# Splitting the Scalar queue's per-row fetches of source features into two batches around the first-layer activation and input copy of each group step

A Trainium2 kernel in raw Bass, reviewed for correctness before it was run.

## The reference

~~~python
import numpy as np
import jax
import jax.numpy as jnp
def _softmax(x, axis=-1):
    return jax.nn.softmax(x, axis=axis)
def _gelu(x):
    return jax.nn.gelu(x, approximate=True)
def _silu(x):
    return jax.nn.silu(x)
def _sigmoid(x):
    return jax.nn.sigmoid(x)
def _layernorm(x, axis=-1, eps=1e-05):
    m = jnp.mean(x, axis=axis, keepdims=True)
    v = jnp.var(x, axis=axis, keepdims=True)
    return (x - m) / jnp.sqrt(v + eps)
def _scatter_add(tgt, idx, src, axis=0):
    return tgt.at[idx].add(src)
def _segment_sum(src, seg, n):
    return jax.ops.segment_sum(src, seg, n)
kernel_name = 'mk_gnn_resnorm_d1_gnn_r8_304728'
def setup_inputs(seed: int=0):
    np.random.seed(seed)
    _w = jnp.asarray
    def _rec_inputs():
        import jax
        import jax.numpy as jnp
        _gk = jax.random.key(seed)
        x = -0.000202 + 1 * jax.random.normal(jax.random.fold_in(_gk, 1), (12500, 64), jnp.float32)
        src = jax.random.randint(jax.random.fold_in(_gk, 2), (400000,), 0, 12500, jnp.int32)
        dst = jax.random.randint(jax.random.fold_in(_gk, 3), (400000,), 0, 12500, jnp.int32)
        _o = jnp.argsort(dst, stable=True)
        src = src[_o]
        dst = dst[_o]
        edge_attr_16 = 0.000196303 + 1.00016 * jax.random.normal(jax.random.fold_in(_gk, 11), (400000, 16), jnp.float32)
        return (x, src, dst, edge_attr_16)
    x, src, dst, edge_attr_16 = _rec_inputs()
    def _L0_gnn_setup():
        import jax, jax.numpy as jnp
        import numpy as np
        N_NODES = 12500
        N_EDGES = 200000
        HIDDEN = 64
        EDGE_DIM = 16
        key = jax.random.key(seed)
        ks = jax.random.split(key, 9)
        x = jax.random.normal(ks[0], (N_NODES, HIDDEN), dtype=jnp.float32)
        edge_index = jax.random.randint(ks[1], (2, N_EDGES), 0, N_NODES, dtype=jnp.int32)
        edge_attr = jax.random.normal(ks[2], (N_EDGES, EDGE_DIM), dtype=jnp.float32)
        s1 = 1.0 / np.sqrt(HIDDEN * 2 + EDGE_DIM)
        s2 = 1.0 / np.sqrt(HIDDEN)
        s3 = 1.0 / np.sqrt(HIDDEN * 2)
        W1 = jax.random.uniform(ks[3], (HIDDEN * 2 + EDGE_DIM, HIDDEN), jnp.float32, -s1, s1)
        b1 = jax.random.uniform(ks[4], (HIDDEN,), jnp.float32, -s1, s1)
        W2 = jax.random.uniform(ks[5], (HIDDEN, HIDDEN), jnp.float32, -s2, s2)
        b2 = jax.random.uniform(ks[6], (HIDDEN,), jnp.float32, -s2, s2)
        W3 = jax.random.uniform(ks[7], (HIDDEN * 2, HIDDEN), jnp.float32, -s3, s3)
        b3 = jax.random.uniform(ks[8], (HIDDEN,), jnp.float32, -s3, s3)
        return {'x': x, 'edge_index': edge_index, 'edge_attr': edge_attr, 'W1': W1, 'b1': b1, 'W2': W2, 'b2': b2, 'W3': W3, 'b3': b3}
    _L0_gnn_all = _L0_gnn_setup()
    _L0_gnn_in = {k: v for k, v in _L0_gnn_all.items() if k in ('W1', 'b1', 'W2', 'b2', 'W3', 'b3')}
    del _L0_gnn_all
    return {'x': x, 'src': src, 'dst': dst, 'edge_attr_16': edge_attr_16, 'L0_gnn_W1': _L0_gnn_in['W1'], 'L0_gnn_b1': _L0_gnn_in['b1'], 'L0_gnn_W2': _L0_gnn_in['W2'], 'L0_gnn_b2': _L0_gnn_in['b2'], 'L0_gnn_W3': _L0_gnn_in['W3'], 'L0_gnn_b3': _L0_gnn_in['b3']}
def reference(x, src, dst, edge_attr_16, L0_gnn_W1, L0_gnn_b1, L0_gnn_W2, L0_gnn_b2, L0_gnn_W3, L0_gnn_b3):
    import jax
    import jax.numpy as jnp
    def _L0_gnn_ref(x, edge_index, edge_attr, W1, b1, W2, b2, W3, b3):
        import jax, jax.numpy as jnp
        import numpy as np
        N_NODES = 12500
        N_EDGES = 200000
        HIDDEN = 64
        EDGE_DIM = 16
        src, dst = (edge_index[0], edge_index[1])
        m_in = jnp.concatenate([x[src], x[dst], edge_attr], axis=-1)
        h = jax.nn.silu(m_in @ W1 + b1)
        messages = jax.nn.silu(h @ W2 + b2)
        agg = jax.ops.segment_sum(messages, dst, num_segments=x.shape[0])
        node_in = jnp.concatenate([x, agg], axis=-1)
        return jax.nn.silu(node_in @ W3 + b3)
    edge_index = jnp.stack([src, dst])
    x = _layernorm(x + _L0_gnn_ref(x, edge_index, edge_attr_16, L0_gnn_W1, L0_gnn_b1, L0_gnn_W2, L0_gnn_b2, L0_gnn_W3, L0_gnn_b3), axis=-1)
    return x
_drawn_inputs = setup_inputs
def setup_inputs(seed=0):
    import zlib
    import numpy as np
    out = dict(_drawn_inputs(seed))
    spreads = {}
    factors = {}
    for name, (base, spread) in spreads.items():
        noise = np.random.default_rng([zlib.crc32(name.encode()), seed]).standard_normal(out[name].shape)
        drawn = base * np.exp(spread * noise) if base else spread * noise
        out[name] = jnp.asarray(drawn.astype(out[name].dtype))
    for name, factor in factors.items():
        out[name] = (out[name] * factor).astype(out[name].dtype)
    return out
~~~

## The kernel before

This version passed the check below.

Parts that the change does not touch are left out, as marked.

~~~python
import concourse.bass as bass
import concourse.mybir as mybir
from contextlib import ExitStack
def gnn_layer(nc, x, src, dst, edge_attr, W1, b1, W2, b2, W3, b3, out):
    F32, I32, F32R = mybir.dt.float32, mybir.dt.int32, mybir.dt.float32r
    ALU, ACT, AX = mybir.AluOpType, mybir.ActivationFunctionType, mybir.AxisListType
    P = 128
    N, H = x.shape
    E, D = edge_attr.shape
    T = 8
    HT = T // 2
    G = P * T
    FULL = E // G
    TT = (E - FULL * G) // P
    assert 0 < TT < T and E == FULL * G + TT * P and 2 * H == P and T * D == P
    NG = FULL + 1
    WIN = P - H - D
    LASTW = N - WIN
    IOTA, KEYS = slice(WIN, 2 * WIN), slice(2 * WIN, 2 * WIN + P)
    UPD = slice(KEYS.stop, HT * P)
    OH, XS, EA = slice(0, WIN), slice(WIN, WIN + H), slice(WIN + H, P)
    NT = -(-N // P)
    NPAD = NT * P
    N0 = (NT - 1) * P
    NREM = N - N0
    EPS = 1e-5
    C = HT * P
    B = 24
    BODIES = FULL // B
    S = 12
    CH = 8
    RING = 3
    NW = 6
    LEAD = 4
    CHUNKS = FULL // CH
    assert B % S == 0 and B == CH * RING and B % NW == 0 and FULL - CHUNKS * CH < CH - 1 and FULL > BODIES * B
    LT = B * G * N // (E * P)
    LN = LT * P
    PER_GROUP = LN // B
    LOTS = BODIES - 1
    LAST_T = NT - LOTS * LT
    SETTLED = 4
    LOT_READ, LOT_SUM, LOT_SILU, LOT_MEAN, LOT_SQ, LOT_STD, LOT_NORM, LOT_STORE = 8, (9, 10), 12, 12, 13, 21, 22, 23
    LOT_LOAD = 2
    LH = LT // 2
    assert LN % B == 0 and LT % 2 == 0 and LAST_T == T and LT < T and SETTLED <= LOT_READ - 2
    QF = FULL // P
    QR = FULL - QF * P
    Q = QF + 1
    PER_BODY = 22
    PICKED = T - 1
    PARTS = 2
    ROW_SETS = 3
    HB = C // H
    ROUNDS = 2
    PICK_BANKS = 3
    PLACES = ROUNDS * HB
    SETS = -(-NT // PLACES)
    PIECES = [(r, c) for r in range(ROUNDS) for c in range(SETS) if c * PLACES + r * HB < NT]
    NP = len(PIECES)
    FIRST = 3
    ROW_MASK, PLACE_SHIFT = P - 1, (PLACES - 1).bit_length()
    PLACE_MASK = P * (PLACES - 1)
    SET_MASK = P * ((1 << (SETS - 1).bit_length()) - 1)
    assert 1 << PLACE_SHIFT == PLACES and (SET_MASK + P) * PLACES > NPAD and SETS * P <= 1024
    def spot(piece):
        return FIRST + piece * B // (PER_BODY * NP)
    def ended(n, r):
        return n * NP + max(j for j, (of, _) in enumerate(PIECES) if of == r)
    PICKS = 0
    while spot(ended(PICKS, ROUNDS - 1)) + LEAD + 1 < FULL:
        PICKS += 1
    BEGUN = [spot(n * NP) for n in range(PICKS)]
    TARGET = [spot(ended(n, ROUNDS - 1)) + LEAD + 1 for n in range(PICKS)]
    PICK_OF = {g: n for n, g in enumerate(TARGET)}
    assert len(set(BEGUN)) == len(PICK_OF) == PICKS and all(e - NP * (ROW_SETS - 1) < n * NP for n in range(PICKS)
                                                            for e in [ended(n, ROUNDS - 1)])
    KEYS_IN, ROWS_IN = ({b - back: n for n, b in enumerate(BEGUN)} for back in (2, 2))
    FIND_IN = {BEGUN[n] - 3: TARGET[n] // CH for n in range(PICKS) if n == 0 or TARGET[n - 1] // CH < TARGET[n] // CH}
    HALF_STEP = PER_BODY * NP // (2 * B)
    def read_in(n, r):
        e = ended(n, r)
        return spot(e) - (e < HALF_STEP or spot(e - HALF_STEP) < spot(e))
    READ_IN = {}
    for n in range(PICKS):
        for r in range(ROUNDS):
            READ_IN.setdefault(read_in(n, r), []).append((n, r))
    def ended_by(g, n, r):
        return spot(ended(n, r)) <= g
    def picked(g):
        return g in PICK_OF
    FETCH = range(S + 2, LEAD - 1, -1)
    ROWS = -(-P // len(FETCH))
    def fetched(g):
        return g % S == 0 and 2 * S <= g < FULL
    def fetched_tile(g):
        return T - 1 - picked(g)
    ROWS_OF = {g - S - 6: g for g in range(FULL) if fetched(g)}
    def tiles_of(g):
        return TT if g == FULL else T - picked(g) - fetched(g)
    def rows_landed(k, v):
        def upto(g):
            return sum(tiles_of(h) for h in range(g % S, g + 1, S))
        return 16 * upto(k * B + v)
    ctx = ExitStack()
    with ctx:
        def sb(name, shape, dt=F32):
            return ctx.enter_context(nc.sbuf_tensor(name, shape, dt))
        def pb(name, banks=()):
            return ctx.enter_context(nc.psum_tensor(name, [P, *banks, C], F32))
        def sem(name):
            return ctx.enter_context(nc.semaphore(name))
        node_d = nc.dram_tensor("node_terms", [NPAD, 2 * H], F32, kind="Internal").ap()
        sums = sb("sums", [P, NPAD])
        parts = sb("parts", [P, PARTS, NT, H], F32R)
        edge_in = sb("edge_in", [P, S, T, P])
        src_i = sb("src_i", [P, RING, CH, T], I32)
        dst_i = sb("dst_i", [P, RING, CH, T], I32)
        ea = sb("ea", [P, RING, CH, T * D])
        dst_g = sums[:, 0:Q * G].bitcast(I32).rearrange("p (q e) -> p q e", e=G)
        xs = sums[:, Q * G:Q * G + NT * H].rearrange("p (k f) -> p k f", f=H)
        changes = [sums[:, Q * G + NT * H + i * G:Q * G + NT * H + (i + 1) * G] for i in range(2)]
        assert (Q + 2) * G + NT * H <= NPAD
        X_AT, X_END = Q * G, Q * G + NT * H
        X_MID = (X_AT + X_END) // 2
        CHECKED = 5 + 3 * (Q + 1)
        CASTS = 12
        ident = sb("ident", [P, P])
        iota = sb("iota", [P, P])
        ones = sb("ones", [P, P])
        zero_col = sb("zero_col", [P, 1])
        w_in = sb("w_in", [P, NW, H])
        w_dst = sb("w_dst", [P, H])
        w_node = sb("w_node", [P, 2, 2, H])
        b_node = sb("b_node", [P, 2, H])
        w2_bd = sb("w2_bd", [P, P])
        w3a = sb("w3a", [P, H])
        b1_col = sb("b1_col", [P, 1])
        b2_rep = sb("b2_rep", [P, H])
        base_bc = sb("base_bc", [P, Q * P])
        row_i = sb("row_i", [1, 2, P], I32)
        base_i = sb("base_i", [1, Q * P], I32)
        no_node = sb("no_node", [P, T], I32)
        hi = sb("hi", [P, Q])
        lo = sb("lo", [P, Q])
        base_g = sb("base_g", [P, Q])
        base_diag = sb("base_diag", [P, Q, P])
        early = sb("early", [P, Q])
        outside = sb("outside", [P, 2])
        outside_all = sb("outside_all", [2, 1])
        flags_i = sb("flags_i", [2, 1], I32)
        tail_dst = sb("tail_dst", [P, TT], I32)
        tail_ends = sb("tail_ends", [P, TT])
        ends = sb("ends", [P, Q + 1])
        ends_all = sb("ends_all", [P, 1])
        key_of = sb("key_of", [P, SETS])
        place_of = sb("place_of", [P, PLACES])
        find_i = sb("find_i", [P, 3, CH], I32)
        find_key = sb("find_key", [P, 2, CH], F32R)
        find_place = sb("find_place", [P, CH])
        ident_r = sb("ident_r", [P, P], F32R)
        hot_place = [sb("hot_place0", [P, 2, CH, HB]), sb("hot_place1", [P, 2, CH, HB], I32)]
        kept = sb("kept", [P, HB, H])
        rows_T = sb("rows_T", [P, ROW_SETS, SETS, P], F32R)
        dst_rel = sb("dst_rel", [P, 2, CH, T])
        in_T = sb("in_T", [P, 2, C])
        h_T = sb("h_T", [P, C])
        msg = sb("msg", [P, HT, 2, H])
        beyond = sb("beyond", [P, 2, CH, T])
        every = sb("every", [P, H])
        pair = sb("pair", [P, 2, 2, H])
        lot_T = sb("lot_T", [P, LN])
        y = sb("y", [P, T, H])
        term = sb("term", [P, T, H])
        total = sb("total", [P, T])
        var = sb("var", [P, T])
        rstd = sb("rstd", [P, T])
        tables = sb("tables", [P, 1])
        done_mark = sb("done_mark", [1, 1])
        in_ps = pb("in_ps", (2,))
        z_ps = [pb("z_ps0"), pb("z_ps1")]
        z1_ps, z2_ps = z_ps
        agg_ps = pb("agg_ps")
        pick_ps = [pb(f"pick_ps{i}") for i in range(PICK_BANKS)]
        s_zeroed = sem("zeroed")
        s_ident = sem("ident_made")
        s_ones = sem("ones_made")
        s_const = sem("iotas_made")
        s_dst_g = sem("dst_g_loaded")
# ... lines 190 to 204 left out
        s_ea = [sem(f"ea_loaded{q}") for q in range(RING)]
        s_row_i = [sem(f"row_indices_loaded{j}") for j in range(2)]
        s_fetched = [[sem(f"rows_fetched{j}_{o}") for o in range(2)] for j in range(2)]
        s_tail = sem("tail_src_loaded")
# ... lines 209 to 264 left out
        ANY = 2
        SRC, DST = 0, 1
        REST = CHUNKS * CH
# ... lines 268 to 280 left out
        BANKS = [(k, min(k + HT, NT)) for k in range(0, NT, HT)]
# ... lines 282 to 299 left out
        def _(sp):
# ... lines 301 to 331 left out
            load_chunk(2, 2)
            for n, (a, b) in enumerate(BANKS):
                sp.wait_ge(s_nodec, n + 1)
                sp.dma_start(node_v[:, a:b, :],
# ... lines 336 to 350 left out
            def load_row_indices(g):
                j, _ = fetch_of(g)
                sp.dma_start(row_i[0:1, j, :], src_v[g:g + 1, :, fetched_tile(g)],
                             allow_slow_non_contiguous=True).then_inc(s_row_i[j], 16)
            def body(k, with_lot=True, last=False):
                for u in range(B):
                    sp.wait_ge(s_z1, done(k, u))
# ... lines 358 to 367 left out
                    if with_lot and u == LOT_STORE:
                        store_lot(k - 1, k - 1)
            def redo(first):
                with sp.Fori(0, LOTS) as b:
                    load_lot(b + first, b)
                    store_lot(b + first, b)
                sp.wait_ge(lots.out, 16 * (first + LOTS + 1))
            for n in range(2):
                sp.wait_ge(s_noded[n], 16 * len(BANKS[n::2]))
            with sp.If(general == 0):
                for g in range(NW):
                    load_window(g, g)
                body(0, with_lot=False)
                for k in range(1, BODIES - 1):
                    body(k)
                body(BODIES - 1, last=True)
                for g in range(BODIES * B + NW, NG):
                    sp.wait_ge(s_z1, g - NW + 1)
# ... lines 386 to 390 left out
            with sp.Else():
# ... lines 392 to 401 left out
                with sp.Fori(1, FULL) as g:
                    sp.wait_ge(a_added, g * NT)
                    sp.nop(nofuse=True)
                    load_any(g)
                sp.wait_ge(a_added, FULL * NT)
# ... lines 407 to 410 left out
                redo(0)
            first = LOTS * LT
            sp.dma_start(y[:, 0:LAST_T - 1, :], x[first * P:N0, :].rearrange("(k p) f -> p k f", p=P)).then_inc(final.x, 16)
            sp.dma_start(y[0:NREM, LAST_T - 1, :], x[N0:N, :]).then_inc(final.x, 16)
            sp.dma_start(term[:, :, :], node_v[:, first:NT, H:2 * H]).then_inc(final.term, 16)
            sp.wait_ge(final.norm, 1)
            sp.dma_start(out[first * P:N0, :].rearrange("(k p) f -> p k f", p=P), y[:, 0:LAST_T - 1, :]).then_inc(final.out, 16)
            sp.dma_start(out[N0:N, :], y[0:NREM, LAST_T - 1, :]).then_inc(final.out, 16)
            sp.wait_ge(final.out, 32)
        @block.gpsimd
        def _(pool):
# ... lines 422 to 425 left out
            nc.gpsimd.iota(iota[:], pattern=[[1, P]], base=0, channel_multiplier=0,
                           allow_small_or_imprecise_dtypes=True).then_inc(s_const, 1)
            nc.gpsimd.iota(early[:], pattern=[[P * PER_GROUP, Q]], base=-PER_GROUP * SETTLED, channel_multiplier=PER_GROUP,
                           allow_small_or_imprecise_dtypes=True).then_inc(s_const, 1)
            nc.gpsimd.iota(key_of[:], pattern=[[P, SETS]], base=0, channel_multiplier=1,
                           allow_small_or_imprecise_dtypes=True).then_inc(s_const, 1)
            nc.gpsimd.iota(place_of[:], pattern=[[P, PLACES]], base=0, channel_multiplier=0,
                           allow_small_or_imprecise_dtypes=True).then_inc(s_const, 1)
            def gather(indices, to_slot, tiles, arrived):
                for t in range(tiles):
                    pool.indirect_dma_start(
                        out=edge_in[:, to_slot, t, XS], out_offset=None, in_=x[:, :],
                        in_offset=bass.IndirectOffsetOnAxis(ap=indices[:, t:t + 1], axis=0),
                    ).then_inc(arrived, 16)
            def fill(k, v, tiles):
                q, column_of = ring(v)
                if column_of == 0:
                    pool.wait_ge(s_src[q], loaded(k, v))
                    pool.nop(nofuse=True)
                gather(src_i[:, q, column_of, :], v % S, tiles, s_xg[v % S])
            for g in range(S):
                fill(0, g, tiles_of(g))
            pool.wait_ge(s_flag, 1)
            general = pool.value_load(flags_i[0:1, 0:1], min_val=0, max_val=1)
            with pool.If(general == 0):
                def refill(k, v, tiles):
                    pool.wait_ge(s_in_T, done(k, v - S))
                    pool.nop(nofuse=True)
                    fill(k, v, tiles)
                for g in range(S, FULL):
                    refill(0, g, tiles_of(g))
                pool.wait_ge(s_in_T, FULL - S + 1)
                pool.wait_ge(s_tail, 16)
                gather(src_i[:, ring(FULL)[0], FULL % CH, :], FULL % S, TT, s_xg[FULL % S])
            with pool.Else():
                def gather_both(tiles):
                    gather(src_i[:, 0, 0, :], SRC, tiles, a_gath[SRC])
                    gather(dst_i[:, 0, 0, :], DST, tiles, a_gath[DST])
                with pool.Fori(0, FULL) as g:
                    pool.wait_ge(a_load, g * 48 + 48)
                    pool.nop(nofuse=True)
                    gather_both(T)
                pool.wait_ge(a_load, FULL * 48 + 48)
                gather_both(TT)
        @block.scalar
        def _(act):
            act.wait_ge(s_zeroed, 2)
            loads = [(w_in[XS, w, :], W1[0:H, :]) for w in range(NW)]
            loads += [(w_in[EA, w, :], W1[2 * H:2 * H + D, :]) for w in range(NW)]
            loads += [(w_dst[XS, :], W1[H:2 * H, :])]
            for a in range(2):
                half = slice(a * H, a * H + H)
                loads += [(w_node[half, a, 0, :], W1[H:2 * H, :]), (w_node[half, a, 1, :], W3[0:H, :]),
                          (w3a[half, :], W3[H:2 * H, :]), (w2_bd[half, half], W2), (b1_col[half, :], column(b1))]
            loads += [(b2_rep[:, :], row(b2).to_broadcast([P, H])), (b_node[:, 1, :], row(b3).to_broadcast([P, H]))]
            assert len(loads) == n_weights
            for to, of in loads:
                act.dma_start(to, of).then_inc(s_w, 16)
            nc.scalar.activation(tables[:, :], zero_col[:, :], ACT.Silu, bias=zero_col[:, :])
            def cast(n):
                a, b = BANKS[n]
                nc.scalar.copy(parts[:, 0, a:b, :], xs[:, a:b, :]).then_inc(s_cast, 1)
            act.wait_ge(s_x, 16 * 2)
            for n in range(CASTS):
                cast(n)
            for n, (a, b) in enumerate(BANKS):
                act.wait_ge(s_xT, n + 1)
                if n >= 2:
                    act.wait_ge(s_node, n - 1)
                nc.scalar.copy(in_T[:, n % 2, 0:(b - a) * H], in_ps[:, n % 2, 0:(b - a) * H]).then_inc(s_xTc, 1)
                if n + CASTS < len(BANKS):
                    cast(n + CASTS)
                elif n == len(BANKS) - CASTS:
                    act.wait_ge(s_chk, CHECKED)
                    nc.scalar.copy(sums[:, 0:X_AT], zero_col[:, :].to_broadcast([P, X_AT]))
                elif n == len(BANKS) - CASTS + 4:
                    nc.scalar.copy(sums[:, X_END:NPAD], zero_col[:, :].to_broadcast([P, NPAD - X_END])).then_inc(s_clear, 1)
            act.wait_ge(s_split, len(BANKS))
            nc.scalar.copy(sums[:, X_AT:X_MID], zero_col[:, :].to_broadcast([P, X_MID - X_AT])).then_inc(s_clear, 1)
            def place_ea(k, v, tail=False):
                q, column_of = ring(v)
                act.wait_ge(s_ea[q], loaded(k, v))
                if tail:
                    act.wait_ge(s_tail_ea, 16)
                nc.scalar.copy(edge_in[:, v % S, :, EA],
                               ea[:, q, column_of, :].rearrange("p (t d) -> p t d", d=D)).then_inc(s_eac, 1)
            def copy_inputs(k, v):
                act.wait_ge(s_in_T, done(k, v))
                nc.scalar.copy(in_T[:, :, :], in_ps[:, :, :]).then_inc(s_in_c, 1)
            def first_silu(k, v):
                act.wait_ge(s_z1, done(k, v))
                nc.scalar.activation(h_T[:, :], z_ps[v % 2][:, :], ACT.Silu, bias=b1_col[:, :]).then_inc(s_h, 1)
            def second_silu(k, v):
                act.wait_ge(s_biased, done(k, v))
                nc.scalar.activation(z_ps[v % 2][:, :], z_ps[v % 2][:, :], ACT.Silu, bias=zero_col[:, :]).then_inc(s_msg, 1)
            act.wait_ge(s_flag, 1)
            general = act.value_load(flags_i[0:1, 0:1], min_val=0, max_val=1)
            late = act.value_load(flags_i[1:2, 0:1], min_val=0, max_val=1)
            def read_lot(n, b):
                nc.scalar.copy(lot_T[:, :], sums[:, bass.ds(b * LN, LN)]).then_inc(lots.read, 1)
            def update(of, n, m):
                act.wait_ge(of.summed, n * 2 + 2)
                nc.scalar.activation(term[:, 0:m, :], term[:, 0:m, :], ACT.Silu, bias=zero_col[:, :]).then_inc(of.upd, 1)
            def deviation(of, n, m):
                act.wait_ge(of.var, n + 1)
                nc.scalar.activation(rstd[:, 0:m], var[:, 0:m], ACT.Sqrt).then_inc(of.std, 1)
                nc.scalar.activation(tables[:, :], zero_col[:, :], ACT.Silu, bias=zero_col[:, :])
            def fetch_rows(g, part):
                j, before = fetch_of(g)
                rows = range(part * ROWS, min(part * ROWS + ROWS, P))
                if part == 0:
                    act.wait_ge(s_row_i[j], before * 16 + 16)
                    act.nop(nofuse=True)
                act.load(row_regs[0:len(rows)], row_i[0:1, j, rows.start:rows.stop])
                for reg, r in zip(row_regs, rows):
                    of = act.snap(reg, min_val=0, max_val=N - 1)
                    act.dma_start(edge_in[r:r + 1, g % S, fetched_tile(g), XS], x[bass.ds(of, 1), :]).then_inc(s_fetched[j][r % 2], 16)
            def step(g):
                k, u = g // B, g % B
                with_lot = 0 < k < BODIES
                second_silu(0, g)
                first_silu(0, g + 1)
                if g + 2 <= FULL:
                    copy_inputs(0, g + 2)
                if g + LEAD <= FULL:
                    place_ea(0, g + LEAD, tail=g + LEAD == FULL)
                for part, ahead in enumerate(FETCH):
                    if fetched(g + ahead):
                        fetch_rows(g + ahead, part)
                if with_lot and u == LOT_READ:
                    act.wait_ge(s_added, done(0, g - 2))
                    read_lot(k - 1, k - 1)
                if with_lot and u == LOT_SILU:
                    update(lots, k - 1, LT)
                if with_lot and u == LOT_STD:
                    deviation(lots, k - 1, LT)
            def redo(first):
                with act.Fori(0, LOTS) as b:
                    act.wait_ge(s_sums, 1)
                    read_lot(b + first, b)
                    update(lots, b + first, LT)
                    deviation(lots, b + first, LT)
            row_regs = [act.alloc_register(f"row{i}") for i in range(ROWS)]
            with act.If(general == 0):
                for g in range(LEAD):
                    place_ea(0, g)
                copy_inputs(0, 0)
                first_silu(0, 0)
                copy_inputs(0, 1)
                for g in range(FULL):
                    step(g)
                second_silu(0, FULL)
                with act.If(late == 1):
                    redo(LOTS)
            with act.Else():
                def any_group(g, loaded_to, tiles):
                    act.wait_ge(a_load, loaded_to)
                    nc.scalar.copy(edge_in[:, SRC, 0:tiles, EA],
                                   ea[:, 0, 0, 0:tiles * D].rearrange("p (t d) -> p t d", d=D)).then_inc(a_eac, 1)
                    act.wait_ge(a_z1, g + 1)
                    nc.scalar.activation(h_T[:, :], z1_ps[:, :], ACT.Silu, bias=b1_col[:, :]).then_inc(a_h, 1)
                    act.wait_ge(a_biased, g + 1)
                    nc.scalar.activation(msg_all, msg_all, ACT.Silu, bias=zero_col[:, :]).then_inc(a_msg, 1)
                act.wait_ge(a_clear, 1)
                with act.Fori(0, FULL) as g:
                    any_group(g, g * 48 + 48, T)
                any_group(FULL, FULL * 48 + 48, TT)
                redo(0)
            update(final, 0, LAST_T)
            deviation(final, 0, LAST_T)
        @block.vector
        def _(dve):
            steps = [0]
            def step_of(ins):
                ins.then_inc(s_chk, 1)
                steps[0] += 1
                dve.wait_ge(s_chk, steps[0])
            nc.vector.memset(dst_g[:, QF, :], N - 1)
            nc.vector.memset(xs[:, NT - 1, :], 0.0).then_inc(s_zeroed, 1)
            nc.vector.memset(w_in[OH, :, :], 0.0)
            nc.vector.memset(w_dst[:, :], 0.0)
            nc.vector.memset(w_node[:, :, :, :], 0.0)
            nc.vector.memset(b_node[:, :, :], 0.0)
            nc.vector.memset(w2_bd[:, :], 0.0)
            nc.vector.memset(zero_col[:, :], 0.0).then_inc(s_zeroed, 1)
            nc.vector.memset(no_node[:, :], -1)
            nc.vector.memset(ones[:, :], 1.0).then_inc(s_ones, 1)
            dve.wait_ge(s_ones, 1)
            nc.vector.memset(y[:, :, :], 0.0).then_inc(lots.out, 16)
            dve.wait_ge(s_dst_g, 5 * 16)
            outer = dst_g[:, :, :].rearrange("p q (r t) -> p q r t", t=T)[:, :, :, 0:T:T - 1]
            nc.vector.tensor_reduce(hi[:, :], outer, AX.XY, ALU.max)
            nc.vector.tensor_reduce(lo[:, :], outer, AX.XY, ALU.min)
            step_of(nc.vector.tensor_scalar(base_g[:, :], dst_g[:, :, 0], float(LASTW), None, ALU.min))
            dve.wait_ge(s_ident, 2)
            nc.vector.tensor_copy(ident_r[:, :], ident[:, :])
            for q in range(Q):
                last = nc.vector.tensor_scalar(base_diag[:, q, :], ident[:, :], base_g[:, q:q + 1], None, ALU.mult)
            step_of(last)
            dve.wait_ge(s_const, 4)
            nc.vector.tensor_copy(agg_ps[:, IOTA], iota[:, OH])
            nc.vector.tensor_sub(hi[:, :], hi[:, :], base_g[:, :])
            nc.vector.tensor_scalar(early[:, :], early[:, :], float(PER_GROUP * (FULL - SETTLED)), None, ALU.min)
            step_of(nc.vector.tensor_sub(lo[:, :], base_g[:, :], lo[:, :]))
            nc.vector.tensor_sub(early[:, :], early[:, :], base_g[:, :])
            step_of(nc.vector.scalar_tensor_tensor(out=hi[:, :], in0=hi[:, :], scalar=float(1 - WIN), in1=lo[:, :],
                                                   op0=ALU.add, op1=ALU.max))
            nc.vector.tensor_reduce(outside[:, 0:1], hi[:, :], AX.X, ALU.max)
            step_of(nc.vector.tensor_tensor(early[:, :], early[:, :], hi[:, :], ALU.max))
            def most_changes(dst_of, n, to, out_of):
                rows = dst_of.shape[1]
                changed = to[:, 0:rows * (n - 1)].rearrange("p (r t) -> p r t", t=n - 1)
                many = to[:, rows * (n - 1):rows * n]
                step_of(nc.vector.tensor_tensor(changed, dst_of[:, :, 1:n], dst_of[:, :, 0:n - 1], ALU.not_equal))
                step_of(nc.vector.tensor_reduce(many, changed, AX.X, ALU.add))
                step_of(nc.vector.tensor_reduce(out_of, many, AX.X, ALU.max))
            for q in range(Q):
                most_changes(dst_g[:, q, :].rearrange("p (r t) -> p r t", t=T), T, changes[q % 2], ends[:, q:q + 1])
            most_changes(tail_dst[:, :].unsqueeze(1), TT, tail_ends, ends[:, Q:Q + 1])
            step_of(nc.vector.tensor_reduce(ends_all[:, :], ends[:, :], AX.X, ALU.max))
            step_of(nc.vector.scalar_tensor_tensor(out=outside[:, 0:1], in0=ends_all[:, :], scalar=-1.0, in1=outside[:, 0:1],
                                                   op0=ALU.add, op1=ALU.max))
            step_of(nc.vector.tensor_reduce(outside[:, 1:2], early[:, :], AX.X, ALU.max))
            dve.wait_ge(s_out_T, 1)
# ... lines 650 to 655 left out
            dve.wait_ge(s_w, 16 * n_weights)
            for n, (a, b) in enumerate(BANKS):
                first, second = (parts[:, i, a:b, :] for i in range(PARTS))
                dve.wait_ge(s_cast, n + 1)
                nc.vector.tensor_sub(second, xs[:, a:b, :], first).then_inc(s_split, 1)
                dve.wait_ge(s_node, n + 1)
                if n >= 2:
                    dve.wait_ge(s_noded[n % 2], 16 * (n // 2))
                nc.vector.tensor_add(staged[n % 2][:, 0:(b - a) * P].rearrange("p (k c) -> p k c", c=P),
                                     pick_ps[n % 2][:, 0:(b - a) * P].rearrange("p (k c) -> p k c", c=P),
                                     b_node[:, :, :].rearrange("p a f -> p (a f)").unsqueeze(1).to_broadcast([P, b - a, P])
                                     ).then_inc(s_nodec, 1)
            dve.wait_ge(s_split, len(BANKS))
            nc.vector.memset(sums[:, X_MID:X_END], 0.0).then_inc(s_clear, 1)
            def window_start(g):
# ... lines 671 to 743 left out
            def pick(n, r):
                at = n * ROUNDS + r
                dve.wait_ge(s_round, at + 1)
                rows = pick_ps[at % PICK_BANKS][:, :].rearrange("p (k f) -> p k f", f=H)
                hot = hot_place[r][:, TARGET[n] // CH % 2, TARGET[n] % CH, :].unsqueeze(2).to_broadcast([P, HB, H])
                if r == 0:
                    if n:
                        dve.wait_ge(s_row, n)
                    nc.vector.tensor_mul(kept[:, :, :], rows, hot).then_inc(s_picked, 1)
                else:
                    dve.wait_ge(s_picked, at)
                    dve.nop(nofuse=True)
                    nc.vector.copy_predicated(kept[:, :, :], hot, rows).then_inc(s_picked, 1)
                    dve.wait_ge(s_picked, at + 1)
                    nc.vector.tensor_reduce(edge_in[:, TARGET[n] % S, PICKED, XS], kept[:, :, :].rearrange("p k f -> p f k"),
# ... lines 759 to 789 left out
            def step(g):
# ... lines 791 to 820 left out
                if with_lot and u == LOT_NORM:
                    normalise(lots, k - 1, LT)
            def redo(first):
                with dve.Fori(0, LOTS) as b:
                    add_term(lots, b + first, 0, LT, pick_ps[0][:, 0:LT * H], b * 2 + (first * 2 + 2), 2)
                    mean(lots, b + first, LT, (b + first) * 16 + 16)
                    squares(lots, b + first, LT)
                    variance(lots, b + first, LT)
                    normalise(lots, b + first, LT)
            with dve.If(general == 0):
                for g in range(LEAD):
# ... lines 832 to 884 left out
        def _(pe):
            pe.wait_ge(s_ident, 2)
            pe.wait_ge(s_chk, 2)
            nc.tensor.matmul(z1_ps[:, 0:Q * P], ones[:, :], base_diag[:, :, :].rearrange("p q c -> p (q c)"),
                             start=True, stop=True).then_inc(s_base, 1)
            pe.wait_ge(s_chk, CHECKED + 3)
            nc.tensor.transpose(z2_ps[0:2, 0:P], outside[:, :], ident[:, :]).then_inc(s_out_T, 1)
            pe.wait_ge(s_x, 16 * 2)
            pe.wait_ge(s_w, 16 * n_weights)
            for n in range(len(BANKS) + 1):
                if n < len(BANKS):
                    a, b = BANKS[n]
                    if n >= 2:
# ... lines 898 to 902 left out
                if n:
# ... lines 904 to 907 left out
                    for j in range((b - a) // 2):
                        last = nc.tensor.matmul(pick_ps[(n - 1) % 2][:, j * 2 * P:(j + 1) * 2 * P],
                                                in_T[:, (n - 1) % 2, j * P:(j + 1) * P],
                                                w_node[:, :, :, :].rearrange("p a b f -> p (a b f)"), start=True, stop=True)
                    last.then_inc(s_node, 1)
            pe.wait_ge(s_nodec, len(BANKS))
            pe.wait_ge(s_flag, 1)
            def transpose_tiles(s):
# ... lines 916 to 919 left out
            def transpose_inputs(k, v):
# ... lines 921 to 923 left out
                if picked(k * B + v):
                    pe.wait_ge(s_row, PICK_OF[k * B + v] + 1)
                if fetched(v):
                    j, before = fetch_of(v)
                    for odd in range(2):
                        pe.wait_ge(s_fetched[j][odd], (before + 1) * (P // 2 * 16))
                transpose_tiles(v % S).then_inc(s_in_T, 1)
            def first_layer(k, v):
                pe.wait_ge(s_win[v % NW], k * (16 * (B // NW)) + 16 * (v // NW + 1))
                pe.wait_ge(s_in_c, done(k, v))
                if v >= 2:
                    wait_for_pair(k, v - 2)
                nc.tensor.matmul(z_ps[v % 2][0:H, :], w_in[:, v % NW, :], in_T[:, 0, :], start=True, stop=True)
                nc.tensor.matmul(z_ps[v % 2][H:P, :], w_in[:, v % NW, :], in_T[:, 1, :], start=True, stop=True).then_inc(s_z1, 1)
            def by_edges(to):
                for c in range(HT):
                    last = nc.tensor.matmul(to[:, c * P:(c + 1) * P], h_T[:, c * P:(c + 1) * P], w2_bd[:, :],
                                            start=True, stop=True)
                return last
            def second_layer(k, v):
                pe.wait_ge(s_h, done(k, v))
                by_edges(z_ps[v % 2]).then_inc(s_z2, 1)
            def spread_keys(n):
                c = TARGET[n] // CH
                pe.wait_ge(s_found, (c - TARGET[0] // CH) * 2 + 2)
                nc.tensor.matmul(agg_ps[:, KEYS], find_key[:, c % 2, TARGET[n] % CH:TARGET[n] % CH + 1].to_broadcast([P, P]),
                                 ident_r[:, :], start=True, stop=True).then_inc(s_keys, 1)
            def wait_for_pair(k, v):
                pe.wait_ge(s_pair, done(k, v))
            def sum_messages(k, v, tail=False):
                for i, tile in ((0, 0), (1, TT - 1 if tail else T - 1)):
                    last = nc.tensor.matmul(agg_ps[i * H:(i + 1) * H, OH], pair[:, v % 2, i, :], edge_in[:, v % S, tile, OH],
                                            start=True, stop=True)
                last.then_inc(s_agg, 1)
            def pick_piece(n, piece):
# ... lines 959 to 979 left out
            def update(of, ps, lot, m, by):
                for t in range(m):
                    last = nc.tensor.matmul(ps[:, t * H:(t + 1) * H], lot[:, t * P:(t + 1) * P], w3a[:, :],
                                            start=True, stop=True)
                last.then_inc(of.z3, by)
            def sum_up(g):
# ... lines 986 to 996 left out
            def step(g):
# ... lines 998 to 1003 left out
                second_layer(0, g + 1)
            def redo(first):
                with pe.Fori(0, LOTS) as b:
                    pe.wait_ge(lots.read, b + (first + 1))
                    update(lots, pick_ps[0], lot_T, LT, 2)
                pe.wait_ge(lots.summed, (first + LOTS) * 2)
            with pe.If(general == 0):
                transpose_inputs(0, 0)
# ... lines 1012 to 1021 left out
            with pe.Else():
                def any_group(g, gathered):
# ... lines 1024 to 1034 left out
                    pe.wait_ge(a_msg, g + 1)
                    pe.nop(nofuse=True)
                    with pe.Fori(0, NT) as k:
                        pe.wait_ge(a_oh, g * NT + k + 1)
# ... lines 1039 to 1048 left out
_INS = ["x", "src", "dst", "edge_attr_16", "L0_gnn_W1", "L0_gnn_b1", "L0_gnn_W2", "L0_gnn_b2", "L0_gnn_W3", "L0_gnn_b3"]
def kernel(**inputs):
# ... lines 1051 to 1056 left out
    for name in _INS:
        a = _np.ascontiguousarray(inputs[name])
        arrays[f"in_{name}_dram"] = a
        args.append(nc.dram_tensor(f"in_{name}_dram", a.shape, _mybir.dt.from_np(a.dtype), kind="ExternalInput").ap())
    out = nc.dram_tensor("out_0_dram", inputs["x"].shape, _mybir.dt.float32, kind="ExternalOutput").ap()
# ... lines 1062 to 1065 left out
~~~

## The change

The Scalar engine issues single-row DMAs that fill one edge tile of every twelfth group, about twelve rows per step over eleven steps. The change divides each step's share. The first `EARLY = 4` rows go out right after `second_silu`, while the engine would otherwise wait for the next first-layer result, and the rest follow `place_ea` as before. Row indices are still loaded into registers once per part, and the total number of DMAs and semaphore increments stays the same.

~~~diff
--- before.py
+++ after.py
@@ -90,8 +90,9 @@
     def picked(g):
         return g in PICK_OF
     FETCH = range(S + 2, LEAD - 1, -1)
     ROWS = -(-P // len(FETCH))
+    EARLY = 4
     def fetched(g):
         return g % S == 0 and 2 * S <= g < FULL
     def fetched_tile(g):
         return T - 1 - picked(g)
@@ -529,30 +530,34 @@
             def deviation(of, n, m):
                 act.wait_ge(of.var, n + 1)
                 nc.scalar.activation(rstd[:, 0:m], var[:, 0:m], ACT.Sqrt).then_inc(of.std, 1)
                 nc.scalar.activation(tables[:, :], zero_col[:, :], ACT.Silu, bias=zero_col[:, :])
-            def fetch_rows(g, part):
+            def fetch_rows(g, part, first, to):
                 j, before = fetch_of(g)
                 rows = range(part * ROWS, min(part * ROWS + ROWS, P))
-                if part == 0:
-                    act.wait_ge(s_row_i[j], before * 16 + 16)
-                    act.nop(nofuse=True)
-                act.load(row_regs[0:len(rows)], row_i[0:1, j, rows.start:rows.stop])
-                for reg, r in zip(row_regs, rows):
+                if first == 0:
+                    if part == 0:
+                        act.wait_ge(s_row_i[j], before * 16 + 16)
+                        act.nop(nofuse=True)
+                    act.load(row_regs[0:len(rows)], row_i[0:1, j, rows.start:rows.stop])
+                for reg, r in list(zip(row_regs, rows))[first:to]:
                     of = act.snap(reg, min_val=0, max_val=N - 1)
                     act.dma_start(edge_in[r:r + 1, g % S, fetched_tile(g), XS], x[bass.ds(of, 1), :]).then_inc(s_fetched[j][r % 2], 16)
+            def fetch_for(g, first, to):
+                for part, ahead in enumerate(FETCH):
+                    if fetched(g + ahead):
+                        fetch_rows(g + ahead, part, first, to)
             def step(g):
                 k, u = g // B, g % B
                 with_lot = 0 < k < BODIES
                 second_silu(0, g)
+                fetch_for(g, 0, EARLY)
                 first_silu(0, g + 1)
                 if g + 2 <= FULL:
                     copy_inputs(0, g + 2)
                 if g + LEAD <= FULL:
                     place_ea(0, g + LEAD, tail=g + LEAD == FULL)
-                for part, ahead in enumerate(FETCH):
-                    if fetched(g + ahead):
-                        fetch_rows(g + ahead, part)
+                fetch_for(g, EARLY, ROWS)
                 if with_lot and u == LOT_READ:
                     act.wait_ge(s_added, done(0, g - 2))
                     read_lot(k - 1, k - 1)
                 if with_lot and u == LOT_SILU:
~~~

## The check

The check is the build for the chip, then a run in the instruction-level simulator with its race detector on. The run must end, and the outputs must be finite and agree with the reference within bounds. The ways it can end:

A. it passes
B. a data race: two accesses to the same memory (SBUF, PSUM or DRAM) that nothing orders, a PSUM bank conflict among them
C. a semaphore race: a wait that different increments can meet, or an increment or clear that is not ordered with a wait and can change what the wait sees
D. deadlock or hang: instructions wait on each other for ever, whether the build finds the cycle, the simulator stops, or the run times out
E. NaN or inf turns up in an output or on the way
F. wrong values: finite, but they differ from the reference by more than the check allows
G. a read of memory that was never written or still holds another tile's data, or an access out of bounds
H. the build refuses the kernel: no space, an operand or instruction that the hardware rules do not allow, or a check of the builder such as low-precision accumulation
I. the chip stops the program with an error

## The review, before the run

**Constants.** E = 400000 and G = 1024 give FULL = 390 and TT = 5. S = 12 and LEAD = 4, so `FETCH = range(S + 2, LEAD - 1, -1)` is 14, 13, …, 4. That is 11 parts, and ROWS = 12. `fetched(g)` holds for 24, 36, …, 384, which is 31 groups, all using slot 0 of `edge_in`.

**`edge_in` slot reuse (highest risk).** The DMA writes `edge_in[r:r + 1, g % S, fetched_tile(g), XS]`. The previous user of that slot is group g − S. Its tiles are read by PE in `transpose_tiles(v % S).then_inc(s_in_T, 1)`.

In step g, part 0 serves target g + 14, whose slot last belonged to group g + 2. In the old order the fetch followed `copy_inputs(0, g + 2)`. That function's `act.wait_ge(s_in_T, done(k, v))` proves the transposes of exactly group g + 2 are finished. The lookahead S + 2 is therefore sized to that wait with no slack.

In the new order, `fetch_for(g, 0, EARLY)` comes before `first_silu` and `copy_inputs`. At that point ACT has observed only `s_in_T` for group g + 1, from the preceding step. First case: step 10, target 24, rows 0 to 3. These go into slot 0, whose group 12 still has to be transposed, and ACT has not yet waited for that.

**Could another wait cover it?**
- `second_silu(0, g)` waits on `s_biased` for g, which follows `second_layer(g)` on PE.
- PE's `step(g - 1)` ends with `second_layer(0, g)`. The transposes of g + 2 also need `in_ps` freed by `copy_inputs(g + 1)`, so their natural place is PE's `step(g)`, after `second_layer(g)`. The body of that step is partly hidden. Putting them earlier would stall the second activation.
- By that order, `s_biased` for g covers the transposes only up to g + 1, one group short.
- `act.wait_ge(s_row_i[j], before * 16 + 16)` covers only SP's index load. SP issues that load at target − 18, after `s_z1` of group g − 4, which says nothing of g + 2.
- `s_xg` for group g + 2 is waited on by PE, not by ACT. Where the old tile came from a Pool gather, that earlier write is unordered against the new one too.

Rows 0 to 3 of each of the 31 targets are thus written with nothing ordering them after the transpose's read. In time the transposes may finish before the DMA lands, but no semaphore says so.

**Parts 1 to 10.** For ahead ≤ 13 the slot's old group is at most g + 1. `copy_inputs` in step g − 1 already waited for that, so both batches are safe. Part 0's second batch also stays safe, because it still follows `copy_inputs(0, g + 2)`.

**Registers.** `row_regs` are loaded when `first == 0` and used again later in the same step. Targets are 12 apart and FETCH spans 11 values, so only one target is active per step. No visible code between the batches overwrites those registers.

**Counts.** `[0:4]` and `[4:12]` cover 12 rows. The last part has rows 120 to 127, split 4 and 4. Each target still gives 64 DMAs per parity, 1024 increments, which matches `(before + 1) * (P // 2 * 16)`.

**`row_i`.** The double buffer is reloaded 24 groups later, at target + 6, while the last register load is at target − 4. Safe.

**Deadlock.** The moved `s_row_i` wait depends on a load gated by z1 of group g − 4, which is already finished. No cycle.

**`s_fetched` reuse.** The next target on the same j starts ten steps after the earlier target. PE has passed its wait by then.

**`edge_in` columns.** `sum_messages` reads OH and `place_ea` writes EA. Both are disjoint from XS.

**Numerics, shapes, PSUM.** Unchanged.

**Least trust:** `fetch_for(g, 0, EARLY)` at ahead = S + 2. It would be sound if FETCH started at S + 1, or if part 0 had no early batch. The remaining doubt is the hidden PE step order.

A 10%, B 84%, C 1%, D 1%, E 0.5%, F 2%, G 0.5%, H 0.5%, I 0.5%.

Forecast: B

## The result

The version failed with a data race.

~~~text
RaceCondition: Single-core race (core 0)
WRITE(edge_in) without proper synchronization with prior op READ(edge_in) which is PE instruction #468, but this WRITE is only synchronized with PE instructions through #456. The current op is SDMA packets on HWDGE queue of Activation (qActDynamicHW) engines 0 (#25 on engine 0).
Prior Instruction I-64220 :  PE Matmult out=[dt.float32@in_ps_set+768:[[1024, 128], [1, 128]]] in=[dt.float32@ident_set:[[128, 128], [1, 128]], dt.float32@edge_in_set+768:[[12288, 128], [1, 128]]] start_tensor_calc=True stop_tensor_calc=True is_transpose=True tile_size=(128, 128) tile_position=(0, 0) 
Current Instruction I-15832 : ACT DMACopy out=[dt.float32@edge_in_set+816:[[12288, 1], [1, 64]], R64[Activation_bcreg0_lo:Activation_bcreg0_hi]] in=[dt.float32@in_x_dram_set:R[Activation_tmp_15830][[64, 1], [1, 64]], R64[Activation_bcreg0_lo:Activation_bcreg0_hi]] queue=qActDynamicHW mode=Copy oob_is_err=True cce_op=AluOpType.bypass single_packet=False ant_dge_precooked=True  update:S[rows_fetched0_0]+=16
~~~

## The repair

A later version passed the same check. Against the failing version:

~~~diff
--- before.py
+++ after.py
@@ -525,44 +525,46 @@
             def read_lot(n, b):
                 nc.scalar.copy(lot_T[:, :], sums[:, bass.ds(b * LN, LN)]).then_inc(lots.read, 1)
             def update(of, n, m):
                 act.wait_ge(of.summed, n * 2 + 2)
                 nc.scalar.activation(term[:, 0:m, :], term[:, 0:m, :], ACT.Silu, bias=zero_col[:, :]).then_inc(of.upd, 1)
             def deviation(of, n, m):
                 act.wait_ge(of.var, n + 1)
                 nc.scalar.activation(rstd[:, 0:m], var[:, 0:m], ACT.Sqrt).then_inc(of.std, 1)
                 nc.scalar.activation(tables[:, :], zero_col[:, :], ACT.Silu, bias=zero_col[:, :])
-            def fetch_rows(g, part, first, to):
+            def fetch_rows(g, part, soon):
                 j, before = fetch_of(g)
                 rows = range(part * ROWS, min(part * ROWS + ROWS, P))
-                if first == 0:
+                early = EARLY if part else 0
+                first, to = (0, early) if soon else (early, ROWS)
+                if soon == (part > 0):
                     if part == 0:
                         act.wait_ge(s_row_i[j], before * 16 + 16)
                         act.nop(nofuse=True)
                     act.load(row_regs[0:len(rows)], row_i[0:1, j, rows.start:rows.stop])
                 for reg, r in list(zip(row_regs, rows))[first:to]:
                     of = act.snap(reg, min_val=0, max_val=N - 1)
                     act.dma_start(edge_in[r:r + 1, g % S, fetched_tile(g), XS], x[bass.ds(of, 1), :]).then_inc(s_fetched[j][r % 2], 16)
-            def fetch_for(g, first, to):
+            def fetch_for(g, soon):
                 for part, ahead in enumerate(FETCH):
                     if fetched(g + ahead):
-                        fetch_rows(g + ahead, part, first, to)
+                        fetch_rows(g + ahead, part, soon)
             def step(g):
                 k, u = g // B, g % B
                 with_lot = 0 < k < BODIES
                 second_silu(0, g)
-                fetch_for(g, 0, EARLY)
+                fetch_for(g, soon=True)
                 first_silu(0, g + 1)
                 if g + 2 <= FULL:
                     copy_inputs(0, g + 2)
                 if g + LEAD <= FULL:
                     place_ea(0, g + LEAD, tail=g + LEAD == FULL)
-                fetch_for(g, EARLY, ROWS)
+                fetch_for(g, soon=False)
                 if with_lot and u == LOT_READ:
                     act.wait_ge(s_added, done(0, g - 2))
                     read_lot(k - 1, k - 1)
                 if with_lot and u == LOT_SILU:
                     update(lots, k - 1, LT)
                 if with_lot and u == LOT_STD:
                     deviation(lots, k - 1, LT)
             def redo(first):
                 with act.Fori(0, LOTS) as b:
~~~

## Why

**The place named.** `edge_in` has shape `[P, S, T, P]`, so one partition row holds 12 × 8 × 128 = 12288 elements. The write at offset 816 is in partition 0. Since WIN = 128 − 64 − 16 = 48, 816 = 6 × 128 + 48, which is slot 0, tile 6, the start of `XS`. The PE read at 768 covers all 128 partitions and all 128 columns of the same slot and tile.

Partition 0 means r = 0, and with ROWS = 12 row 0 belongs to part 0. `FETCH = range(S + 2, LEAD - 1, -1)` gives part 0 the lookahead 14 = S + 2. The reported DMA therefore serves target g + 14 and is issued in step g.

**The fault.** Slot `g % S` of target g + 14 was last used by group g + 2. Its tiles are read by the transposes that end in `transpose_tiles(v % S).then_inc(s_in_T, 1)`. On ACT, the wait that covers them is inside `copy_inputs(0, g + 2)`: `act.wait_ge(s_in_T, done(k, v))`.

The old step issued all fetches after that call, and lookahead S + 2 used it exactly. The change placed `fetch_for(g, 0, EARLY)` between `second_silu(0, g)` and `first_silu(0, g + 1)`. At that point ACT has waited on `s_in_T` only for group g + 1, in the step before.

The other waits that ACT has passed in this step are `s_biased` for g and, in part 0, `s_row_i`. Neither proves that the transposes of g + 2 are done. The tool says the same: the read is PE instruction #468, and the write is ordered only behind PE instructions through #456.

Parts 1 to 10 have lookahead 13 or less, so the slot's previous group is at most g + 1. ACT has already waited for that group.

**The repair.** The cure is `early = EARLY if part else 0` together with `first, to = (0, early) if soon else (early, ROWS)`. For part 0 the early range is (0, 0) and the late range is (0, ROWS). All twelve rows of that part again follow `copy_inputs(0, g + 2)`. The other parts keep their four early rows.

This restores a real order: `s_in_T` is raised by the transposes that read the slot, and ACT waits for it before issuing the DMA. It does not merely quiet the detector. The passing run also supports the claim that early rows are safe for parts 1 to 10.

`if soon == (part > 0):` makes each part load its registers once, in the first call that issues rows. For part 0 this moves the `s_row_i` wait and the load to the late call. Keeping `first == 0` would only have loaded part 0's registers twice, so by reading this line has no share in curing the race (not run). The rename from `first, to` to `soon` is plumbing.

**Not settled.** Slot 0 and tile 6 fit any target that is also picked, so slot and tile alone do not fix the step. Group 24 is the earliest candidate: TARGET[14] = 3 + (14 × 13 + 12) × 24 // 286 + 5 = 24. The tool reports only row 0. That rows 1 to 3, and other targets, race as well follows from the code and is not shown. The body of PE's `step` is partly left out, so the exact instructions between #456 and #468 are unknown.

## On a chip

By the code, it can do harm: if the DMA lands before the PE transposes the tile, up to four edges of group g + 2 use the source features of edges in group g + 14, and the sums come out finite but wrong with no error. The Trainium skill's architecture page calls unsynchronised concurrent access to the same memory a real hazard. How often the roughly 0.6 µs first-byte latency given on the skill's DMA page would let the transposes win is not shown.

## The review in hindsight

The review was right in both letter and place. The deciding step was to match lookahead S + 2 to the previous user of the slot, group g + 2, and then to find the one wait that covers it: "The lookahead S + 2 is therefore sized to that wait with no slack." It then asked which `s_in_T` value ACT had seen at the new position and found g + 1.

It also tested the substitutes, `s_biased` and `s_row_i`, one by one. PE's step order was partly hidden there, so it inferred that the transposes of g + 2 come after `second_layer(g)`. The tool's gap between #456 and #468 confirms that ACT's knowledge stopped short of the read.

Separating part 0 from parts 1 to 10 was correct, and the shown repair has the form it offered: "if part 0 had no early batch". Its other suggestion, starting FETCH at S + 1, was not run. No real flaw affects the verdict.

## What to carry to other kernels

When instructions move earlier within a step, list the waits they used to stand behind and check which of them also protected the destination buffer. For a ring of S slots filled at lookahead S + d, compute the slot's previous user (step + d) and require a wait that covers that user's last read of the columns to be written before the write is issued. Check the largest lookahead separately, because it may be the only part that depends on the latest wait, as here, where the other parts could stay early.
